# A change to a kernel

A Trainium2 kernel in Tile for eight cores. Each change is traced through the code before it is run; then its result is given, and at the end why.

## The inputs

From the reference program:

~~~python
kernel_name = 'mk_prb_d1_jaxref_r8_639fe7'
~~~

The reference program's inputs, by name, type and shape, before any split over the cores:

~~~text
L0_attn_x: bfloat16 [32, 256, 128]
L0_attn_W_el: bfloat16 [128, 24]
L0_attn_b_el: bfloat16 [24]
L0_attn_W_le: bfloat16 [24, 128]
L0_attn_b_le: bfloat16 [128]
L0_ffn_router_w: bfloat16 [8, 128]
L0_ffn_w1: bfloat16 [8, 512, 128]
L0_ffn_b1: bfloat16 [8, 512]
L0_ffn_w2: bfloat16 [8, 128, 512]
L0_ffn_b2: bfloat16 [8, 128]
~~~

## The kernel

This version passes the check below. Lines that stand in the diff are not repeated here, as marked.

~~~python
import numpy as np
import ml_dtypes
import concourse.bass as bass
from concourse import mybir
from concourse.libnrt import (
    TRN2_NUM_CORES_PER_NODE,
    PhysicalAddress,
    get_dma_mask_from_physical,
    logical_to_physical_core_id,
)
F32 = mybir.dt.float32
BF16 = mybir.dt.bfloat16
ALU = mybir.AluOpType
ACTF = mybir.ActivationFunctionType
AX = mybir.AxisListType
ENG = mybir.EngineType
P = 128
NC = 8
E = 8
J = 8
CHUNKS = [(0, 4), (4, 2), (6, 2)]
U = 3
C = 128
NODE = TRN2_NUM_CORES_PER_NODE
_A = np.array([[1, 1, 1, 0, 1, 1, 1, 0, 0, 0, 1, 1], [1, 1, 0, 1, 1, 1, 0, 0, 0, 1, 1, 0], [1, 0, 1, 1, 1, 0, 0, 0, 1, 1, 0, 1], [0, 1, 1, 1, 0, 0, 0, 1, 1, 0, 1, 1], [0, 0, 0, 0, 1, 1, 1, 1, 1, 1, 1, 1], [1, 1, 1, 1, 0, 0, 0, 0, 0, 0, 0, 0], [0, 0, 0, 0, 1, 1, 1, 1, 0, 0, 0, 0], [1, 1, 0, 0, 1, 1, 0, 0, 1, 1, 0, 0], [1, 0, 1, 0, 1, 0, 1, 0, 1, 0, 1, 0], [0, 1, 0, 1, 0, 1, 0, 1, 0, 1, 0, 1], [1, 0, 0, 1, 1, 0, 0, 1, 1, 0, 0, 1], [0, 1, 1, 0, 0, 1, 1, 0, 0, 1, 1, 0]], dtype=np.float32)
# ... lines 26 to 57 stand in the diff
    H = np.concatenate([_A.T, np.eye(12, dtype=np.float32)], axis=1)
    for g in range(4):
        for jj in range(12):
            for i in range(24):
                out[i * 4 + g, 1, jj * 4 + g] = H[jj, i]
            for i in range(12):
                out[jj * 4 + g, 2, i * 4 + g] = 1.0
    return out.astype(ml_dtypes.bfloat16)
def kernel(tc, ins, outs):
    nc = tc.nc
    ins = {k: v[tuple(slice(None) for _ in v.shape)] for k, v in ins.items()}
    x = ins["L0_attn_x"]
    w_el, b_el = ins["L0_attn_W_el"], ins["L0_attn_b_el"]
    w_le, b_le = ins["L0_attn_W_le"], ins["L0_attn_b_le"]
    rw, w1, b1 = ins["L0_ffn_router_w"], ins["L0_ffn_w1"], ins["L0_ffn_b1"]
# ... lines 73 to 109 stand in the diff
        bel = const.tile([1, 24], BF16, name="bel")
# ... lines 111 to 147 stand in the diff
            load[k] += cs if k == "s" else cv
# ... lines 149 to 354 stand in the diff
            opened.add(c)
        def base(c):
            j0, n = CHUNKS[c]
            for q in range(n):
                j = j0 + q
                acc_mm(c, q, xnT[c][:, q * P : q * P + P], Cm[:])
                acc_mm(c, q, corr[:, (j % 2) * P : (j % 2) * P + P], wlg[:, j // 2, :])
                acc_mm(c, q, GT[:], b2g[:, j, :])
# ... lines 363 to 372 stand in the diff
            pk = 512 // w
            t = ph.tile([P, 512], F32, name="h", tag="h")
            for i in range(pk):
# ... lines 376 to 382 stand in the diff
        def ffn2(e, c, q, hs, y, last):
            w = CHUNKS[c][1] * P
            pk = 512 // w
            for k in range(4):
                o = (k % pk) * w + q * P
                lhsT, rhs = hs[k // pk][:, o : o + P], W2T[e][:, k, :]
                if y is None:
                    acc_mm(c, q, lhsT, rhs, last and k == 3)
                else:
                    nc.tensor.matmul(y[:, q, :], lhsT=lhsT, rhs=rhs, start=(k == 0), stop=(k == 3))
        def gate(e, c, y):
            j0, n = CHUNKS[c]
            for q in range(n):
                j = j0 + q
                in1 = xs[c][:, q, :] if e == 0 else acc[:, j, :]
                v.scalar_tensor_tensor(out=acc[:, j, :], in0=y[:, q, :], scalar=G[:, j, e : e + 1], in1=in1,
                                       op0=ALU.mult, op1=ALU.add)
                load["v"] += 0.26
# ... lines 401 to 444 stand in the diff
                    xin = gated(*blocks[i + 1])
        out_core = out.flatten_outer_dims().rearrange("(r t) c -> r t c", r=NC)
        rx = [work.tile([P, NC - 1, n, C], BF16, name=f"rx{c}") for c, (_, n) in enumerate(CHUNKS)]
        with tc.collective(replica_groups=[list(range(NC))], shared_outs=[t[:] for t in rx], sems=len(CHUNKS)) as cc:
            for c, (j0, n) in enumerate(CHUNKS):
                dst = out_core[:, j0 * P : (j0 + n) * P, :].rearrange("r (p j) c -> p r j c", j=n)
                for arm in tc.SwitchCoreId([ENG.Pool, ENG.SP], n=4 * NODE):
                    lg = arm.logical
                    rank = lg % NC
                    chip0 = lg - rank
                    phys = [logical_to_physical_core_id(chip0 % NODE + r, arm.node_id_4 & 1, trn_type="TRN2") for r in range(NC)]
                    if rank != 0:
                        pa = PhysicalAddress.from_phys(phys[0])
                        mask = get_dma_mask_from_physical(phys[rank], phys[0])
                        cc.remote_dma(rx[c][:, rank - 1, :, :], ob[c][:], remote_sem=cc.sems[c],
                                      pid=pa.pnc, routing_id=pa.rid, dma_engine_mask=mask)
                    else:
                        if c == 0:
                            cc.wait_entry_barrier(synchronizes=[])
                        m = sum(bin(get_dma_mask_from_physical(phys[r], phys[0])).count("1") for r in range(1, NC))
                        nc.sync.dma_start(out=dst[:, 0], in_=ob[c][:])
                        cc.wait_inc(cc.sems[c], m, acquire=[rx[c][:]])
                        nc.sync.dma_start(out=dst[:, 1:NC], in_=rx[c][:])
~~~

## The check

Each version is built for the chip and then run in the instruction-level simulator with its race detector on. The run must end, and the outputs must be finite and agree with the reference within bounds. A version can fail by a data race, a semaphore race, a deadlock, NaN or inf, wrong values, a read of memory that it has not written, or a refusal by the build. The simulator fills memory that was never written with NaN and refuses most reads of bytes that still belong to an earlier tile. Tile gives a tile its slot at its first write; tiles of one tag take their slots in the order in which the code first writes them, while other ready work may be reordered; a deadlock over slots is found when the kernel is built. The race detector takes semaphore waits and drains, with what follows from them, as order. Queue order serves between TensorE's matmuls and transposes, except in the row-tile case below; on another engine it does not order a compute instruction's write after an earlier compute instruction's read, whatever the distance. It also counts as data races, when nothing orders them, two engines on one PSUM bank and 32-partition quadrant, reads included; two matmuls from different row tiles of one tiling mode into one bank and quadrant; and two Pool instructions in which different Q7 cores both read or both write the same 16 partitions, the cores being counted from each operand's start partition. A wait on an engine's compute instruction covers its earlier compute instructions. Most reads of SBUF or PSUM bytes last written under another tensor's name are refused, padding included.

## Change 1, to the kernel above

~~~diff
--- before.py
+++ after.py
@@ -26,32 +26,32 @@
 def input_shard_spec():
     return {}
 def _const_f32():
+    out = np.zeros((128, 117), np.float64)
+    ka = np.abs(np.fft.fftfreq(128)).astype(np.float32).astype(np.float64) + 1e-8
+    out[:, 0] = -0.5 * ka
+    out[:, 1] = -0.1 * ka * ka
+    out[:, 2] = np.pi - ka
+    out[:, 3] = np.pi / 2 + ka
+    lx = np.log(np.array([2.0, 4.0, 8.0, 16.0, 32.0]))
+    n = 5.0
+    den = n * np.sum(lx * lx) - np.sum(lx) ** 2
+    out[:, 4:9] = -(n * lx - np.sum(lx)) / den
+    out[:, 9:17] = np.arange(8)
+    for g in range(4):
+        out[g:96:4, 17 + g] = 1.0
+    for j in range(8):
+        out[j:64:8, 21 + j] = 1.0
+    flat = np.arange(8)[None, :] * 128 + np.arange(128)[:, None]
+    for i, size in enumerate((4, 16, 64, 256, 1024)):
+        out[:, 29 + 8 * i : 37 + 8 * i] = (flat < size) / size
+        out[:, 69 + 8 * i : 77 + 8 * i] = flat < size
+    out[:8, 109:117] = np.eye(8)
+    return out.astype(np.float32)
+def _const_cas():
     k = np.arange(128)
     ang = 2 * np.pi * np.outer(k, k) / 128
     cas = np.cos(ang) + np.sin(ang)
-    out = np.zeros((128, 296), np.float64)
-    out[:, 0:128] = cas
-    out[:, 128:256] = cas - cas[:, 0:1]
-    ka = np.abs(np.fft.fftfreq(128)).astype(np.float32).astype(np.float64) + 1e-8
-    out[:, 256] = -0.5 * ka
-    out[:, 257] = -0.1 * ka * ka
-    out[:, 258] = np.pi - ka
-    out[:, 259] = np.pi / 2 + ka
-    lx = np.log(np.array([2.0, 4.0, 8.0, 16.0, 32.0]))
-    n = 5.0
-    den = n * np.sum(lx * lx) - np.sum(lx) ** 2
-    out[:, 260:265] = -(n * lx - np.sum(lx)) / den
-    out[:, 265:273] = 8.0 - np.arange(8)
-    for g in range(4):
-        out[g:96:4, 273 + g] = 1.0
-    for j in range(8):
-        out[j:64:8, 277 + j] = 1.0
-    rows = [1, 1, 1, 2, 8]
-    size = [4, 16, 64, 256, 1024]
-    for i in range(5):
-        out[: rows[i], 285 + i] = 1.0 / size[i]
-        out[: rows[i], 290 + i] = 1.0
-    return out.astype(np.float32)
+    return np.concatenate([cas, cas - cas[:, 0:1]], axis=1).astype(np.float32)
 def _const_bf16():
     out = np.zeros((128, 3, 128), np.float32)
     out[:, 0, :] = np.eye(128)
@@ -73,37 +73,32 @@
     w2, b2 = ins["L0_ffn_w2"], ins["L0_ffn_b2"]
     out = outs[0][:, :, :]
     cf_d = nc.inline_tensor(_const_f32(), "ecc_cf")
+    cs_d = nc.inline_tensor(_const_cas(), "ecc_cas")
     cb_d = nc.inline_tensor(_const_bf16(), "ecc_cb")
     v = nc.vector
+    a = nc.scalar
     import contextlib
     with contextlib.ExitStack() as st:
         const = st.enter_context(tc.tile_pool(name="const", bufs=1))
         work = st.enter_context(tc.tile_pool(name="work", bufs=1))
-        hpool = st.enter_context(tc.tile_pool(name="hpool", bufs=10))
+        hpool = st.enter_context(tc.tile_pool(name="hpool", bufs=12))
         xpool = st.enter_context(tc.tile_pool(name="xpool", bufs=4))
         dram = st.enter_context(tc.tile_pool(name="dram", bufs=1, space=bass.MemoryType.DRAM))
         ph = st.enter_context(tc.tile_pool(name="ph", bufs=4, space=bass.MemoryType.PSUM))
         py = st.enter_context(tc.tile_pool(name="py", bufs=2, space=bass.MemoryType.PSUM))
         pm = st.enter_context(tc.tile_pool(name="pm", bufs=2, space=bass.MemoryType.PSUM))
+        st.enter_context(tc.manual_schedule(engines={ENG.PE, ENG.DVE, ENG.Activation, ENG.Pool, ENG.SP}))
         def misc(shape, dt):
             return pm.tile(shape, dt, tag="m", name="m")
-        x_core = x.flatten_outer_dims().rearrange("(r t) c -> r t c", r=NC)
-        xs = []
-        pid = nc.sync.partition_id()
-        for c, (j0, n) in enumerate(CHUNKS):
-            t = work.tile([P, n, C], BF16, name=f"xs{c}")
-            nc.sync.dma_start(
-                out=t[:],
-                in_=x_core[bass.ds(pid, 1), j0 * P : (j0 + n) * P, :].rearrange("r (p j) c -> (r p) j c", j=n),
-            )
-            xs.append(t)
         xh = work.tile([8, C], BF16, name="xh")
-        cf = const.tile([P, 296], F32, name="cf")
+        cf = const.tile([P, 117], F32, name="cf")
+        cas = const.tile([P, 256], F32, name="cas")
         cb = const.tile([P, 3, P], BF16, name="cb")
-        W1n = [work.tile([P, 4, C], BF16, name=f"w1n{e}") for e in range(E)]
+        W1n = work.tile([P, E, 4, C], BF16, name="w1n")
+        W2n = work.tile([P, E, 512], BF16, name="w2n")
         W1p = [work.tile([P, 4, C], BF16, name=f"w1p{e}") for e in range(E)]
-        W2n = [work.tile([P, 512], BF16, name=f"w2n{e}") for e in range(E)]
-        w1v = w1.rearrange("e (p k) c -> e p k c", k=4)
+        w1v = w1.rearrange("e (p k) c -> p e k c", k=4)
+        w2v = w2.rearrange("e c f -> c e f")
         b1b = const.tile([P, E, 4], BF16, name="b1b")
         rwT = const.tile([P, E], BF16, name="rwT")
         wel = const.tile([P, 24], BF16, name="wel")
@@ -111,37 +106,43 @@
         ble = const.tile([1, C], BF16, name="ble")
         wle = const.tile([P, C], BF16, name="wle")
         b2r = const.tile([64, C], BF16, name="b2r")
-        def load_w(e, eng):
-            eng.dma_start(out=W1n[e][:], in_=w1v[e])
-            eng.dma_start(out=W2n[e][:], in_=w2[e])
+        x_core = x.flatten_outer_dims().rearrange("(r t) c -> r t c", r=NC)
+        xa = work.tile([P, 4, C], BF16, name="xa")
+        xb = work.tile([P, 2, 2, C], BF16, name="xb")
+        xs = [xa[:], xb[:, 0], xb[:, 1]]
+        xtile = lambda j: xa[:, j, :] if j < 4 else xb[:, (j - 4) // 2, j % 2, :]
         with nc.allow_non_contiguous_dma(reason="small strided loads"):
-            nc.scalar.dma_start(out=cb[:], in_=cb_d[:, :, :])
-            load_w(0, nc.scalar)
-            nc.gpsimd.dma_start(out=b1b[:], in_=b1.rearrange("e (p k) -> p e k", k=4))
-            nc.gpsimd.dma_start(out=rwT[:], in_=rw.rearrange("e c -> c e"))
+            a.dma_start(out=cb[:], in_=cb_d[:, :, :])
+            a.dma_start(out=W1n[:, 0], in_=w1v[:, 0])
+            a.dma_start(out=b1b[:], in_=b1.rearrange("e (p k) -> p e k", k=4))
+            pid = nc.sync.partition_id()
+            nc.sync.dma_start(
+                out=xa[:], in_=x_core[bass.ds(pid, 1), 0:512, :].rearrange("r (p j) c -> (r p) j c", j=4)
+            )
+            nc.sync.dma_start(
+                out=xb[:], in_=x_core[bass.ds(pid, 1), 512:1024, :].rearrange("r (h p j) c -> p (r h) j c", h=2, j=2)
+            )
+            a.dma_start(out=W2n[:, 0], in_=w2v[:, 0])
+            nc.sync.dma_start(out=rwT[:], in_=rw.rearrange("e c -> c e"))
+            nc.sync.dma_start(out=cf[:], in_=cf_d[:, :])
+            for e0, e1 in ((1, 2), (2, 4), (4, 6), (6, 8)):
+                nc.sync.dma_start(out=W1n[:, e0:e1], in_=w1v[:, e0:e1])
+                nc.sync.dma_start(out=W2n[:, e0:e1], in_=w2v[:, e0:e1])
+            nc.sync.dma_start(out=cas[:], in_=cs_d[:, :])
             nc.gpsimd.dma_start(out=xh[:], in_=x[0, 0:8, :])
-            load_w(1, nc.sync)
-            load_w(2, nc.sync)
-            nc.sync.dma_start(out=cf[:], in_=cf_d[:, :])
-            nc.gpsimd.dma_start(out=wel[:], in_=w_el[:, :])
-            nc.gpsimd.dma_start(out=bel[:], in_=b_el.unsqueeze(0))
-            nc.gpsimd.dma_start(out=ble[:], in_=b_le.unsqueeze(0))
-            nc.gpsimd.memset(wle[:], 0.0)
-            nc.gpsimd.dma_start(out=wle[0:96, :], in_=w_le.unsqueeze(1).broadcast_to([24, 4, C]))
-            nc.gpsimd.dma_start(out=b2r[:], in_=b2.unsqueeze(1).broadcast_to([E, 8, C]))
-            for e in range(3, E):
-                load_w(e, nc.sync)
         ident = cb[:, 0, :]
-        code = cf[:, 265:273]
-        ones_f = const.tile([8, P], F32, name="ones_f")
+        ones_f = const.tile([P, P], F32, name="ones_f")
         ones_b = const.tile([P, P], BF16, name="ones_b")
         epsT = const.tile([P, 1], F32, name="epsT")
         XN = work.tile([P, J, C], BF16, name="XN")
+        v.memset(ones_b[:], 1.0)
         v.memset(epsT[:], 1e-5)
         v.memset(XN[:, :, 0:1], 1.0)
         v.memset(ones_f[:], 1.0)
-        v.memset(ones_b[:], 1.0)
-        nc.scalar.preload_act_table_set("natural_log_exp_and_others")
+        a.preload_act_table_set("natural_log_exp_and_others")
+        warm = ph.tile([P, 512], F32, name="h", tag="h")
+        for i in range(24):
+            nc.tensor.matmul(warm[:, 0:128], lhsT=ones_b[:], rhs=ones_b[:], start=True, stop=True)
         load = {"s": 0.0, "v": 0.0}
         def pick(cs, cv):
             k = "s" if load["s"] + cs <= load["v"] + cv else "v"
@@ -149,206 +150,258 @@
             return k
         def copy(dst, src, k):
             if k == "s":
-                nc.scalar.copy(dst, src)
+                a.copy(dst, src)
             else:
                 v.tensor_copy(dst, src)
+        W1T, W2T = {}, {}
+        def shift_w(e, eng):
+            eng.tensor_tensor(out=W1p[e][:, :, 1:C], in0=W1n[:, e, :, 1:C],
+                              in1=W1n[:, e, :, 0:1].broadcast_to([P, 4, C - 1]), op=ALU.subtract)
+            eng.tensor_copy(W1p[e][:, :, 0:1], b1b[:, e, :].unsqueeze(2))
+        def transposes(t, o, src):
+            for k in range(4):
+                nc.tensor.transpose(t[:, o + k, :], src(k), ident)
+        def prep_w(e, ev=None):
+            t = misc([P, 8, P], BF16)
+            transposes(t, 4, lambda k: W2n[:, e, :].rearrange("c (p k) -> c k p", k=4)[:, k, :])
+            transposes(t, 0, lambda k: W1p[e][:, k, :])
+            wt = work.tile([P, 8, P], BF16, name=f"wt{e}")
+            copy(wt[:], t[:], ev or pick(0.9, 0.6))
+            W1T[e], W2T[e] = wt[:, 0:4, :], wt[:, 4:8, :]
         mv = work.tile([P, J, 2], F32, name="mv")
         rstd = work.tile([P, J], F32, name="rstd")
-        xnT = [work.tile([P, n * P], BF16, name=f"xnT{c}") for c, (_, n) in enumerate(CHUNKS)]
-        xT = [work.tile([P, n * P], BF16, name=f"xT{c}") for c, (_, n) in enumerate(CHUNKS)]
-        def raw_transpose(c):
-            j0, n = CHUNKS[c]
-            t = misc([P, n, P], BF16)
-            for j in range(n):
-                nc.tensor.transpose(t[:, j, :], xs[c][:, j, :], ident)
-            nc.scalar.copy(xT[c][:], t[:].rearrange("p j t -> p (j t)"))
-        def layernorm(c):
-            j0, n = CHUNKS[c]
-            for j in range(n):
-                stt = work.tile([P, 6], F32, name="bnst", tag="bnst", bufs=4)
-                v.bn_stats(stt[:], xs[c][:, j, :])
-                v.bn_aggr(mv[:, j0 + j, :], stt[:])
-            r = rstd[:, j0 : j0 + n]
-            nc.scalar.activation(r, mv[:, j0 : j0 + n, 1], ACTF.Ln, bias=epsT[:], scale=1.0)
-            nc.scalar.activation(r, r, ACTF.Exp, scale=-0.5)
-            t = misc([P, n, P], BF16)
-            for j in range(n):
-                v.tensor_scalar(
-                    out=XN[:, j0 + j, 1:C], in0=xs[c][:, j, 1:C], scalar1=mv[:, j0 + j, 0:1],
-                    scalar2=rstd[:, j0 + j : j0 + j + 1], op0=ALU.subtract, op1=ALU.mult,
-                )
-                nc.tensor.transpose(t[:, j, :], XN[:, j0 + j, :], ident)
-            v.tensor_copy(xnT[c][:], t[:].rearrange("p j t -> p (j t)"))
-        W1T, W2T = {}, {}
-        def shift_w(e, eng):
-            eng.tensor_tensor(out=W1p[e][:, :, 1:C], in0=W1n[e][:, :, 1:C],
-                              in1=W1n[e][:, :, 0:1].broadcast_to([P, 4, C - 1]), op=ALU.subtract)
-            eng.tensor_copy(W1p[e][:, :, 0:1], b1b[:, e, :].unsqueeze(2))
-        def prep_w(e, ev):
-            t = misc([P, 8, P], BF16)
-            for k in range(4):
-                nc.tensor.transpose(t[:, 4 + k, :], W2n[e][:].rearrange("c (p k) -> c k p", k=4)[:, k, :], ident)
-            for k in range(4):
-                nc.tensor.transpose(t[:, k, :], W1p[e][:, k, :], ident)
-            wt = work.tile([P, 8, P], BF16, name=f"wt{e}")
-            copy(wt[:], t[:], ev)
-            W1T[e], W2T[e] = wt[:, 0:4, :], wt[:, 4:8, :]
+        xnTh = [work.tile([P, 512], BF16, name=f"xnT{h}") for h in range(2)]
+        xTh = [work.tile([P, 512], BF16, name=f"xT{h}") for h in range(2)]
+        xnT = [xnTh[0][:], xnTh[1][:, 0:256], xnTh[1][:, 256:512]]
+        st6 = work.tile([P, J + 1, 6], F32, name="st6")
+        mvh = work.tile([8, 2], F32, name="mvh")
+        rh = work.tile([8, 1], F32, name="rh")
+        s8 = work.tile([8, C], F32, name="s8")
+        def raw_transpose(h):
+            t = misc([P, 4, P], BF16)
+            transposes(t, 0, lambda k: xtile(4 * h + k))
+            return t
+        def stats(js):
+            for j in js:
+                v.bn_stats(st6[:, j, :], xtile(j))
+            for j in js:
+                v.bn_aggr(mv[:, j, :], st6[:, j, :])
+        def rs(dst, var, eps):
+            a.activation(dst, var, ACTF.Ln, bias=eps, scale=1.0)
+            a.activation(dst, dst, ACTF.Exp, scale=-0.5)
+        def normalize(j):
+            v.tensor_scalar(out=XN[:, j, 1:C], in0=xtile(j)[:, 1:C], scalar1=mv[:, j, 0:1],
+                            scalar2=rstd[:, j : j + 1], op0=ALU.subtract, op1=ALU.mult)
+        B = [P, J, E]
+        rt = misc([P, 72], F32)
         shift_w(0, v)
-        raw_transpose(0)
-        layernorm(0)
-        prep_w(0, "s")
-        raw_transpose(1)
-        raw_transpose(2)
-        layernorm(1)
-        layernorm(2)
+        tw = ph.tile([P, 8, P], BF16, name="h", tag="h")
+        wt0 = work.tile([P, 8, P], BF16, name="wt0")
+        W1T[0], W2T[0] = wt0[:, 0:4, :], wt0[:, 4:8, :]
+        transposes(tw, 4, lambda k: W2n[:, 0, :].rearrange("c (p k) -> c k p", k=4)[:, k, :])
+        transposes(tw, 0, lambda k: W1p[0][:, k, :])
+        tr = ph.tile([P, 4, P], BF16, name="h", tag="h")
+        transposes(tr, 0, lambda k: xtile(k))
+        a.copy(wt0[:], tw[:])
+        stats(range(4))
+        a.copy(xTh[0][:], tr[:].rearrange("p j t -> p (j t)"))
+        tr1 = ph.tile([P, 4, P], BF16, name="h", tag="h")
+        transposes(tr1, 0, lambda k: xtile(4 + k))
+        rs(rstd[:, 0:4], mv[:, 0:4, 1], epsT[:])
+        v.bn_stats(st6[0:8, J, :], xh[:])
+        v.bn_aggr(mvh[:], st6[0:8, J, :])
+        a.copy(xTh[1][:], tr1[:].rearrange("p j t -> p (j t)"))
+        stats((4, 5))
+        rs(rh[:], mvh[:, 1:2], epsT[0:8, :])
+        nc.tensor.matmul(rt[:, 64:72], lhsT=ones_b[:], rhs=rwT[:], start=True, stop=True)
+        for j in range(J):
+            nc.tensor.matmul(rt[:, 8 * j : 8 * j + 8], lhsT=xTh[j // 4][:, (j % 4) * P : (j % 4) * P + P],
+                             rhs=rwT[:], start=True, stop=True)
         for e in range(1, E):
-            shift_w(e, v if e < 3 else nc.gpsimd)
+            shift_w(e, nc.gpsimd)
+        tn = misc([P, 4, P], BF16)
+        for j in range(4):
+            normalize(j)
+            nc.tensor.transpose(tn[:, j, :], XN[:, j, :], ident)
+        v.tensor_scalar(out=s8[:], in0=xh[:], scalar1=mvh[:, 0:1], scalar2=rh[:], op0=ALU.subtract, op1=ALU.mult)
+        v.tensor_copy(xnTh[0][:], tn[:].rearrange("p j t -> p (j t)"))
+        stats((6, 7))
+        rs(rstd[:, 4:8], mv[:, 4:8, 1], epsT[:])
         acc = work.tile([P, J, C], F32, name="acc")
         ob = [work.tile([P, n, C], BF16, name=f"ob{c}") for c, (_, n) in enumerate(CHUNKS)]
-        G = work.tile([P, J, E], F32, name="G")
+        G = work.tile(B, F32, name="G")
         GT = work.tile([64, P], BF16, name="GT")
         gd = dram.tile([E, J * P], BF16, name="gd")
-        gB = [work.tile([P, E - U, n * P], BF16, name=f"gB{c}") for c, (_, n) in enumerate(CHUNKS)]
+        gBh = [work.tile([P, E - U, 512], BF16, name=f"gB{h}") for h in range(2)]
+        gB = [gBh[0][:], gBh[1][:, :, 0:256], gBh[1][:, :, 256:512]]
+        Cm = work.tile([P, P], BF16, name="Cm")
+        CWg = work.tile([P, 4, P], BF16, name="CWg")
+        welf = const.tile([P, 24], F32, name="welf")
+        corr = work.tile([P, 256], BF16, name="corr")
+        wlg = const.tile([P, 4, C], BF16, name="wlg")
+        b2g = const.tile([64, J, C], BF16, name="b2g")
+        with nc.allow_non_contiguous_dma(reason="small strided loads"):
+            nc.gpsimd.dma_start(out=wel[:], in_=w_el[:, :])
+            nc.gpsimd.dma_start(out=bel[:], in_=b_el.unsqueeze(0))
+            nc.gpsimd.dma_start(out=ble[:], in_=b_le.unsqueeze(0))
+            nc.gpsimd.memset(wle[:], 0.0)
+            nc.gpsimd.dma_start(out=wle[0:96, :], in_=w_le.unsqueeze(1).broadcast_to([24, 4, C]))
+            nc.gpsimd.dma_start(out=b2r[:], in_=b2.unsqueeze(1).broadcast_to([E, 8, C]))
+        nc.gpsimd.memset(CWg[:], 0.0)
+        nc.gpsimd.tensor_copy(welf[:], wel[:])
+        nc.gpsimd.tensor_tensor(out=wlg[:], in0=wle[:].unsqueeze(1).broadcast_to([P, 4, C]),
+                                in1=cf[:, 17:21].unsqueeze(2).broadcast_to([P, 4, C]), op=ALU.mult)
+        nc.gpsimd.tensor_tensor(out=b2g[:], in0=b2r[:].unsqueeze(1).broadcast_to([64, J, C]),
+                                in1=cf[0:64, 21:29].unsqueeze(2).broadcast_to([64, J, C]), op=ALU.mult)
+        def second_half():
+            t = misc([P, 4, P], BF16)
+            for j in range(4, 8):
+                normalize(j)
+                nc.tensor.transpose(t[:, j - 4, :], XN[:, j, :], ident)
+                yield 0.23
+            v.tensor_copy(xnTh[1][:], t[:].rearrange("p j t -> p (j t)"))
+            yield 0.33
         def router():
-            t = misc([P, 72], F32)
-            nc.tensor.matmul(t[:, 64:72], lhsT=ones_b[:], rhs=rwT[:], start=True, stop=True)
-            for c, (j0, n) in enumerate(CHUNKS):
-                for j in range(n):
-                    nc.tensor.matmul(t[:, 8 * (j0 + j) : 8 * (j0 + j) + 8], lhsT=xT[c][:, j * P : j * P + P],
-                                     rhs=rwT[:], start=True, stop=True)
-            raw = work.tile([P, 72], F32, name="raw")
-            v.tensor_copy(raw[:], t[:])
-            rawv = raw[:, 0:64].rearrange("p (j e) -> p j e", e=E)
-            B = [P, J, E]
             L = work.tile(B, F32, name="L")
             S = work.tile([P, J], F32, name="S")
             T1 = work.tile(B, F32, name="T1")
             OH = work.tile(B, F32, name="OH")
             EX = work.tile(B, F32, name="EX")
             Z = work.tile([P, J], F32, name="Z")
-            bj = lambda a: a.unsqueeze(1).broadcast_to(B)
-            be = lambda a: a.unsqueeze(2).broadcast_to(B)
-            v.tensor_tensor(out=T1[:], in0=be(mv[:, :, 0]), in1=bj(raw[:, 64:72]), op=ALU.mult)
-            v.tensor_tensor(out=L[:], in0=rawv, in1=T1[:], op=ALU.subtract)
-            v.tensor_tensor(out=L[:], in0=L[:], in1=be(rstd[:]), op=ALU.mult)
-            v.tensor_reduce(out=S[:], in_=L[:], axis=AX.X, op=ALU.max)
-            v.tensor_tensor(out=L[:], in0=L[:], in1=be(S[:]), op=ALU.subtract)
-            nc.scalar.activation(EX[:], L[:], ACTF.Exp)
-            v.scalar_tensor_tensor(out=T1[:], in0=L[:], scalar=0.0, in1=bj(code), op0=ALU.is_equal, op1=ALU.mult)
-            v.tensor_reduce(out=S[:], in_=T1[:], axis=AX.X, op=ALU.max)
-            v.tensor_tensor(out=OH[:], in0=bj(code), in1=be(S[:]), op=ALU.is_equal)
-            v.scalar_tensor_tensor(out=L[:], in0=OH[:], scalar=-1e30, in1=L[:], op0=ALU.mult, op1=ALU.add)
-            v.tensor_reduce(out=S[:], in_=L[:], axis=AX.X, op=ALU.max)
-            v.tensor_tensor(out=T1[:], in0=L[:], in1=be(S[:]), op=ALU.is_equal)
-            v.tensor_tensor(out=T1[:], in0=T1[:], in1=bj(code), op=ALU.mult)
-            v.tensor_reduce(out=S[:], in_=T1[:], axis=AX.X, op=ALU.max)
-            v.tensor_tensor(out=T1[:], in0=bj(code), in1=be(S[:]), op=ALU.is_equal)
-            v.tensor_tensor(out=OH[:], in0=OH[:], in1=T1[:], op=ALU.add)
+            M8 = work.tile(B, F32, name="M8")
+            IX = work.tile(B, mybir.dt.uint16, name="IX")
+            bj = lambda t: t.unsqueeze(1).broadcast_to(B)
+            be = lambda t: t.unsqueeze(2).broadcast_to(B)
+            v.tensor_tensor(out=T1[:], in0=bj(rt[:, 64:72]), in1=be(mv[:, :, 0]), op=ALU.mult)
+            yield 0.26
+            v.tensor_tensor(out=L[:], in0=rt[:, 0:64].rearrange("p (j e) -> p j e", e=E), in1=T1[:], op=ALU.subtract)
+            yield 0.26
+            for j in range(J):
+                v.max(M8[:, j, :], L[:, j, :])
+            yield 0.6
+            v.tensor_tensor(out=T1[:], in0=L[:], in1=be(M8[:, :, 0]), op=ALU.subtract)
+            for j in range(J):
+                v.max_index(IX[:, j, :], M8[:, j, :], L[:, j, :])
+                if j == 3:
+                    v.tensor_tensor(out=T1[:], in0=T1[:], in1=be(rstd[:]), op=ALU.mult)
+            a.activation(EX[:], T1[:], ACTF.Exp)
+            yield 1.2
+            v.tensor_tensor(out=OH[:], in0=bj(cf[:, 9:17]), in1=be(IX[:, :, 0]), op=ALU.is_equal)
+            v.tensor_tensor(out=L[:], in0=bj(cf[:, 9:17]), in1=be(IX[:, :, 1]), op=ALU.is_equal)
             v.tensor_reduce(out=Z[:], in_=EX[:], axis=AX.X, op=ALU.add)
+            v.tensor_tensor(out=OH[:], in0=OH[:], in1=L[:], op=ALU.add)
+            yield 0.6
             v.tensor_tensor(out=EX[:], in0=EX[:], in1=OH[:], op=ALU.mult)
+            yield 0.26
             v.tensor_reduce(out=S[:], in_=EX[:], axis=AX.X, op=ALU.add)
+            yield 0.26
             v.scalar_tensor_tensor(out=S[:], in0=Z[:], scalar=1e-9, in1=S[:], op0=ALU.mult, op1=ALU.add)
+            yield 0.2
             v.reciprocal(S[:], S[:])
+            yield 0.25
             v.tensor_tensor(out=G[:], in0=EX[:], in1=be(S[:]), op=ALU.mult)
             gb = work.tile([P, E, J], BF16, name="gb")
             v.tensor_copy(gb[:], G[:].rearrange("p j e -> p e j"))
+            yield 0.5
+            yield 0.3
             t2 = misc([64, P], BF16)
             nc.tensor.transpose(t2[:], gb[:].rearrange("p e j -> p (e j)"), ident)
             v.tensor_copy(GT[:], t2[:])
             nc.sync.dma_start(out=gd[:].rearrange("e (j p) -> (e j) p", j=J), in_=GT[:])
-            j0, n = CHUNKS[0]
             for e0, e1 in ((U, U + 1), (U + 1, E)):
-                nc.sync.dma_start(out=gB[0][:, e0 - U : e1 - U, :],
-                                  in_=gd[e0:e1, 0 : n * P].unsqueeze(0).broadcast_to([P, e1 - e0, n * P]))
-            for c in (1, 2):
-                j0, n = CHUNKS[c]
-                nc.sync.dma_start(out=gB[c][:], in_=gd[U:E, j0 * P : (j0 + n) * P].unsqueeze(0).broadcast_to([P, E - U, n * P]))
-        Cm = work.tile([P, P], BF16, name="Cm")
-        CWg = work.tile([P, 4, P], BF16, name="CWg")
-        welf = const.tile([P, 24], F32, name="welf")
+                for h in range(2):
+                    nc.sync.dma_start(out=gBh[h][:, e0 - U : e1 - U, :],
+                                      in_=gd[e0:e1, h * 512 : h * 512 + 512].unsqueeze(0).broadcast_to([P, e1 - e0, 512]))
+            yield 0.3
         def fractal():
-            st6 = work.tile([8, 6], F32, name="st6")
-            mvh = work.tile([8, 2], F32, name="mvh")
-            rh = work.tile([8, 1], F32, name="rh")
-            s = work.tile([8, C], F32, name="s")
-            S5 = work.tile([8, 5], F32, name="S5")
-            junk = work.tile([8, C], F32, name="junk")
-            cnt = work.tile([8, 5], F32, name="cnt")
-            v.bn_stats(st6[:], xh[:])
-            v.bn_aggr(mvh[:], st6[:])
-            nc.scalar.activation(rh[:], mvh[:, 1:2], ACTF.Ln, bias=epsT[0:8, :], scale=1.0)
-            nc.scalar.activation(rh[:], rh[:], ACTF.Exp, scale=-0.5)
-            v.tensor_scalar(out=s[:], in0=xh[:], scalar1=mvh[:, 0:1], scalar2=rh[:], op0=ALU.subtract, op1=ALU.mult)
-            width = [4, 16, 64, 128, 128]
-            for i, n in enumerate(width):
-                v.tensor_reduce(out=S5[:, i : i + 1], in_=s[:, 0:n], axis=AX.X, op=ALU.add)
-            v.tensor_tensor(out=S5[:], in0=S5[:], in1=cf[0:8, 285:290], op=ALU.mult)
-            t = misc([P, 16], F32)
-            nc.tensor.matmul(t[0:8, 0:5], lhsT=ones_f[:, 0:8], rhs=S5[:], start=True, stop=True)
-            mean = work.tile([8, 5], F32, name="mean")
-            v.tensor_copy(mean[:], t[0:8, 0:5])
-            for i, n in enumerate(width):
-                v.tensor_scalar(out=junk[:, 0:n], in0=s[:, 0:n], scalar1=mean[:, i : i + 1], scalar2=0.0,
-                                op0=ALU.is_gt, op1=ALU.add, accum_out=cnt[:, i : i + 1])
-            v.tensor_tensor(out=cnt[:], in0=cnt[:], in1=cf[0:8, 290:295], op=ALU.mult)
-            t2 = misc([P, 16], F32)
-            nc.tensor.matmul(t2[:, 0:5], lhsT=ones_f[:], rhs=cnt[:], start=True, stop=True)
+            D5 = [P, 5, 8]
+            b5 = lambda t: t.unsqueeze(1).broadcast_to(D5)
+            sT = work.tile([P, 8], F32, name="sT")
+            pr = work.tile(D5, F32, name="pr")
+            mean = work.tile([P, 5], F32, name="mean")
             ly = work.tile([P, 5], F32, name="ly")
             D = work.tile([P, 1], F32, name="D")
             wd = work.tile([P, 1], F32, name="wd")
             ar = work.tile([P, 2], F32, name="ar")
-            v.tensor_scalar_max(ly[:], t2[:, 0:5], 1.0)
-            nc.scalar.activation(ly[:], ly[:], ACTF.Ln)
-            v.tensor_tensor(out=ly[:], in0=ly[:], in1=cf[:, 260:265], op=ALU.mult)
+            t = misc([P, 512], F32)
+            nc.tensor.matmul(t[:, 0:8], lhsT=s8[:], rhs=cf[0:8, 109:117], start=True, stop=True)
+            v.tensor_copy(sT[:], t[:, 0:8])
+            yield 0.26
+            v.tensor_tensor(out=pr[:], in0=b5(sT[:]), in1=cf[:, 29:69].rearrange("p (i r) -> p i r", r=8), op=ALU.mult)
+            yield 0.5
+            nc.tensor.matmul(t[:, 64:104], lhsT=ones_f[:], rhs=pr[:].rearrange("p i r -> p (i r)"), start=True, stop=True)
+            yield 0.2
+            v.tensor_reduce(out=mean[:], in_=t[:, 64:104].rearrange("p (i r) -> p i r", r=8), axis=AX.X, op=ALU.add)
+            yield 0.26
+            v.tensor_tensor(out=pr[:], in0=b5(sT[:]), in1=mean[:].unsqueeze(2).broadcast_to(D5), op=ALU.is_gt)
+            yield 0.26
+            v.tensor_tensor(out=pr[:], in0=pr[:], in1=cf[:, 69:109].rearrange("p (i r) -> p i r", r=8), op=ALU.mult)
+            yield 0.5
+            nc.tensor.matmul(t[:, 128:168], lhsT=ones_f[:], rhs=pr[:].rearrange("p i r -> p (i r)"), start=True, stop=True)
+            yield 0.2
+            v.tensor_reduce(out=ly[:], in_=t[:, 128:168].rearrange("p (i r) -> p i r", r=8), axis=AX.X, op=ALU.add)
+            yield 0.2
+            v.tensor_scalar_max(ly[:], ly[:], 1.0)
+            yield 0.2
+            a.activation(ly[:], ly[:], ACTF.Ln)
+            yield 0.5
+            v.tensor_tensor(out=ly[:], in0=ly[:], in1=cf[:, 4:9], op=ALU.mult)
+            yield 0.2
             v.tensor_reduce(out=D[:], in_=ly[:], axis=AX.X, op=ALU.add)
+            yield 0.2
             v.tensor_scalar(out=D[:], in0=D[:], scalar1=1.0, scalar2=2.0, op0=ALU.max, op1=ALU.min)
+            yield 0.2
             v.tensor_scalar(out=wd[:], in0=D[:], scalar1=0.2, scalar2=1.0, op0=ALU.mult, op1=ALU.add)
+            v.scalar_tensor_tensor(out=ar[:], in0=cf[:, 0:2], scalar=D[:], in1=cf[:, 2:4], op0=ALU.mult, op1=ALU.add)
+            yield 0.26
             v.tensor_tensor(out=wd[:], in0=wd[:], in1=D[:], op=ALU.mult)
-            v.scalar_tensor_tensor(out=ar[:], in0=cf[:, 256:258], scalar=D[:], in1=cf[:, 258:260], op0=ALU.mult, op1=ALU.add)
+            yield 0.2
             v.tensor_scalar(out=ar[:], in0=ar[:], scalar1=wd[:], scalar2=None, op0=ALU.subtract)
-            nc.scalar.activation(ar[:], ar[:], ACTF.Sin)
+            yield 0.2
+            a.activation(ar[:], ar[:], ACTF.Sin)
+            load["s"] += 1.3
+            nc.tensor.matmul(t[:, 256:280], lhsT=cas[:, 0:128], rhs=welf[:], start=True, stop=True)
+            yield 1.5
             f = work.tile([P, 1], F32, name="f")
             v.tensor_tensor(out=f[:], in0=ar[:, 0:1], in1=ar[:, 1:2], op=ALU.mult)
-            tu = misc([P, 24], F32)
-            nc.tensor.matmul(tu[:], lhsT=cf[:, 0:128], rhs=welf[:], start=True, stop=True)
+            yield 0.2
             vv = work.tile([P, 24], F32, name="vv")
-            v.tensor_scalar(out=vv[:], in0=tu[:], scalar1=f[:], scalar2=1.0 / 128, op0=ALU.mult, op1=ALU.mult)
+            v.tensor_scalar(out=vv[:], in0=t[:, 256:280], scalar1=f[:], scalar2=1.0 / 128, op0=ALU.mult, op1=ALU.mult)
             cs = work.tile([P, P], F32, name="cs")
-            v.tensor_scalar(out=cs[:], in0=cf[:, 0:128], scalar1=f[:], scalar2=1.0 / 128, op0=ALU.mult, op1=ALU.mult)
-            t4 = misc([P, 24], F32)
-            nc.tensor.matmul(t4[:], lhsT=cf[:, 128:256], rhs=vv[:], start=True, stop=False)
-            nc.tensor.matmul(t4[:], lhsT=ident[0:1, :], rhs=bel[:], start=False, stop=True)
+            v.tensor_scalar(out=cs[:], in0=cas[:, 0:128], scalar1=f[:], scalar2=1.0 / 128, op0=ALU.mult, op1=ALU.mult)
+            yield 0.6
+            t4 = misc([P, 160], F32)
+            nc.tensor.matmul(t4[:, 128:152], lhsT=cas[:, 128:256], rhs=vv[:], start=True, stop=False)
+            nc.tensor.matmul(t4[:, 128:152], lhsT=ident[0:1, :], rhs=bel[:], start=False, stop=True)
+            nc.tensor.matmul(t4[:, 0:128], lhsT=cas[:, 128:256], rhs=cs[:], start=True, stop=False)
+            nc.tensor.matmul(t4[:, 0:128], lhsT=ident[0:1, :], rhs=ble[:], start=False, stop=True)
+            yield 0.4
             for g in range(4):
-                v.tensor_copy(CWg[:, g, g:96:4], t4[:])
-            t3 = misc([P, P], F32)
-            nc.tensor.matmul(t3[:], lhsT=cf[:, 128:256], rhs=cs[:], start=True, stop=False)
-            nc.tensor.matmul(t3[:], lhsT=ident[0:1, :], rhs=ble[:], start=False, stop=True)
-            v.tensor_copy(Cm[:], t3[:])
-        corr = work.tile([P, 256], BF16, name="corr")
-        wlg = const.tile([P, 4, C], BF16, name="wlg")
-        b2g = const.tile([64, J, C], BF16, name="b2g")
-        nc.gpsimd.memset(CWg[:], 0.0)
-        nc.gpsimd.tensor_copy(welf[:], wel[:])
-        for g in range(4):
-            nc.gpsimd.tensor_scalar(out=wlg[:, g, :], in0=wle[:], scalar1=cf[:, 273 + g : 274 + g], scalar2=None, op0=ALU.mult)
-        for j in range(J):
-            nc.gpsimd.tensor_scalar(out=b2g[:, j, :], in0=b2r[:], scalar1=cf[0:64, 277 + j : 278 + j], scalar2=None, op0=ALU.mult)
+                v.tensor_copy(CWg[:, g, g:96:4], t4[:, 128:152])
+            v.tensor_copy(Cm[:], t4[:, 0:128])
+            yield 0.6
         def golay():
-            t = misc([P, 256], F32)
-            parts = [xnT[0][:, 0:256], xnT[0][:, 256:512], xnT[1][:], xnT[2][:]]
+            t = misc([P, 512], F32)
+            parts = [xnTh[g // 2][:, (g % 2) * 256 : (g % 2) * 256 + 256] for g in range(4)]
             for g in range(4):
-                nc.tensor.matmul(t[:], lhsT=CWg[:, g, :], rhs=parts[g], start=(g == 0), stop=(g == 3))
+                nc.tensor.matmul(t[:, 0:256], lhsT=CWg[:, g, :], rhs=parts[g], start=(g == 0), stop=(g == 3))
+            yield 0.8
             bits = work.tile([P, 256], BF16, name="bits")
-            v.tensor_scalar(out=bits[:], in0=t[:], scalar1=0.0, scalar2=None, op0=ALU.is_gt)
-            t2 = misc([P, 256], F32)
-            nc.tensor.matmul(t2[:], lhsT=cb[:, 1, :], rhs=bits[:], start=True, stop=True)
+            v.tensor_scalar(out=bits[:], in0=t[:, 0:256], scalar1=0.0, scalar2=None, op0=ALU.is_gt)
+            yield 0.6
+            nc.tensor.matmul(t[:, 256:512], lhsT=cb[:, 1, :], rhs=bits[:], start=True, stop=True)
+            yield 0.5
             syn = work.tile([P, 256], BF16, name="syn")
-            v.tensor_scalar(out=syn[:], in0=t2[:], scalar1=0.5, scalar2=None, op0=ALU.is_gt)
+            v.tensor_scalar(out=syn[:], in0=t[:, 256:512], scalar1=0.5, scalar2=None, op0=ALU.is_gt)
+            yield 0.6
             t3 = misc([P, 256], F32)
             nc.tensor.matmul(t3[:], lhsT=cb[:, 2, :], rhs=syn[:], start=True, stop=True)
+            yield 0.5
             fix = work.tile([P, 256], BF16, name="fix")
             v.scalar_tensor_tensor(out=fix[:], in0=t3[:], scalar=3.5, in1=syn[:], op0=ALU.is_le, op1=ALU.mult)
+            yield 0.4
             v.tensor_tensor(out=corr[:], in0=bits[:], in1=fix[:], op=ALU.not_equal)
+            yield 0.3
         yacc, opened = {}, set()
         def acc_mm(c, q, lhsT, rhs, last=False):
             nc.tensor.matmul(yacc[c][:, q, :], lhsT=lhsT, rhs=rhs, start=c not in opened, stop=last, skip_group_check=True)
@@ -363,10 +416,10 @@
         def gated(e, c):
             if e < U:
                 return xnT[c]
+            w = CHUNKS[c][1] * P
             xg = xpool.tile([P, 512], BF16, name="xg", tag="xg")
-            w = CHUNKS[c][1] * P
-            v.tensor_tensor(out=xg[:, 0:w], in0=xnT[c][:], in1=gB[c][:, e - U, :], op=ALU.mult)
-            load["v"] += 0.4 * w / 512
+            v.tensor_tensor(out=xg[:, 0:w], in0=xnT[c], in1=gB[c][:, e - U, :], op=ALU.mult)
+            load["v"] += 0.34 * w / 512
             return xg
         def ffn1(e, c, u, xin):
             w = CHUNKS[c][1] * P
@@ -376,7 +429,7 @@
                 nc.tensor.matmul(t[:, i * w : i * w + w], lhsT=W1T[e][:, u * pk + i, :], rhs=xin[:, 0:w], start=True, stop=True)
             hs = hpool.tile([P, 512], BF16, name="hs", tag="hs")
             if pick(0.48, 0.6) == "s":
-                nc.scalar.activation(hs[:], t[:], ACTF.Relu)
+                a.activation(hs[:], t[:], ACTF.Relu)
             else:
                 v.tensor_scalar_max(hs[:], t[:], 0.0)
             return hs
@@ -401,44 +454,53 @@
         def finish_chunk(c):
             j0, n = CHUNKS[c]
             v.tensor_tensor(out=ob[c][:], in0=yacc[c][:], in1=acc[:, j0 : j0 + n, :], op=ALU.add)
-        blocks = [(e, c) for c in range(len(CHUNKS)) for e in range(E)]
-        load["v"] = 6.0
+        def background():
+            yield from second_half()
+            yield from router()
+            yield from fractal()
+            yield from golay()
+        bg = background()
+        credit = 0.0
+        def pump(t):
+            nonlocal credit
+            credit += t
+            while credit > 0:
+                d = next(bg, None)
+                if d is None:
+                    credit = 0.0
+                    return
+                credit -= d
+                load["v"] += 0.6 * d
+        blocks = [(e, c) for e in range(E) for c in (0, 1)] + [(e, 2) for e in range(E)]
         prev = None
         xin = gated(*blocks[0])
         for i, b in enumerate(blocks + [None]):
-            cur = []
-            y = None
+            cur, y, qs = [], None, []
             if prev is not None:
                 pe, pc, phs = prev
                 pn = CHUNKS[pc][1]
+                qs = list(range(pn))
                 if pe < U:
                     y = py.tile([P, pn, C], F32, name="y", tag="y")
                 elif pe == U:
                     yacc[pc] = py.tile([P, pn, C], F32, name="y", tag="y")
-                    if pc > 0:
-                        base(pc)
-                if pc == 0 and pe == E - 1:
-                    base(0)
+                    if pc == 2:
+                        base(2)
+                if pc < 2 and pe == E - 1:
+                    base(pc)
             steps = 0 if b is None else CHUNKS[b[1]][1]
-            qs = list(range(pn)) if prev is not None else []
+            if b is not None and b[1] == 0 and b[0] + 1 < E:
+                prep_w(b[0] + 1, "s" if b[0] == 0 else None)
             for k in range(max(steps, len(qs))):
                 if k < steps:
                     cur.append(ffn1(b[0], b[1], k, xin))
                 if k < len(qs):
                     ffn2(pe, pc, qs[k], phs, y, pe == E - 1)
+                pump(0.5)
             if y is not None:
                 gate(pe, pc, y)
             if prev is not None and pe == E - 1:
                 finish_chunk(pc)
-            if i == 0:
-                prep_w(1, "v")
-                router()
-                prep_w(2, "s")
-                fractal()
-            elif i + 2 < E:
-                prep_w(i + 2, "v" if i % 2 else "s")
-            if i == 2:
-                golay()
             if b is not None:
                 prev = (b[0], b[1], cur)
                 if i + 1 < len(blocks):
~~~

### Trace

1. The hunks in order.
   - Constants: `cf` becomes 117 columns wide, and the cas matrices move to `cas` (256 columns).
   - Pools and loads: `hpool` has 12 buffers, and `manual_schedule` covers five engines. `W1n` and `W2n` become single tiles, x arrives in `xa` and `xb`, and the DMAs move between queues. 24 warm-up matmuls go to a `ph` tile.
   - Prologue: the transposes into `tw`, `tr` and `tr1` go through tag `h`, `rt` stays open in tag `m`, and the statistics split into three `stats` calls.
   - `second_half`, `router`, `fractal` and `golay` become generators. The router uses `max`/`max_index`, and `gBh` replaces `gB`.
   - `gated` and `ffn1`: renames and a load estimate.
   - Main loop: blocks interleave chunks 0 and 1 per expert, `pump(0.5)` advances the generators, and the inline `router()`, `fractal()` and `golay()` calls are removed.

2. Constant columns. `cf[:, 0:4]` holds the ka terms, 4:9 the slopes, 9:17 the expert numbers, 17:21 and 21:29 the masks, 29:69 and 69:109 the five size masks, and 109:117 the 8x8 identity. The readers `cf[:, 4:9]`, `cf[:, 9:17]`, `cf[0:64, 21:29]` and `cf[0:8, 109:117]` agree, and all columns come from one DMA. Closed.

3. x layout. `xb` takes token 512 + 256h + 2p + j. The output view for chunk 1 is `(p j)` with j=2 from row 512, and chunk 2 starts at row 768. These match h=0 and h=1. Both halves of `xb` are written before `stats((4, 5))`. The views `xa[:]` and `xb[:, 0]` are taken before the write, but the accesses themselves follow the DMA. Closed.

4. PSUM space. `ph` has 4 slots, `py` 2 and `pm` 2, each one 2 KiB bank: 8 banks in all. `tw` is 8*128*2 = 2048 bytes, which fits. `warm`, `tw`, `tr` and `tr1` fill four slots, and the latter three are evacuated by the ACT copies that follow. Closed.

5. Does the long-lived `rt` exhaust tag `m`? `tn` is read by `v.tensor_copy(xnTh[0][:], ...)` in the prologue, so its slot returns. `prep_w(1, "s")` takes it and its copy is emitted at once, then `second_half` takes it. The next claimant is `prep_w(2)` at i=2. The pump count therefore matters.

6. Pump by hand, with `credit` starting at 0 and a generator segment running while credit is positive. Block 0 is (0,0): `steps` = 4, `qs` empty, so 4 trips.
   - Trip 1: 0.5, three yields of 0.23, leaving -0.19.
   - Trip 2: 0.31, then 0.23 and 0.33, leaving -0.25. `second_half` has emitted its last copy.
   - Trip 3: 0.25, the T1 product (0.26), leaving -0.01.
   - Trip 4: 0.49, the L subtraction (0.26) and the `v.max` group (0.6), leaving -0.37.

   `rt` has its last reader by the end of i=0 and both `m` slots come free before `prep_w(2)`. The slot suspicion closes.

7. Block i=1 is (0,1): `steps` = 2 and `qs` = 4 entries from the previous block (0,0), so 4 trips.
   - Trip 5: 0.13, the `max_index` and `EX` segment (1.2), leaving -1.07.
   - Trip 6: -0.57. Trip 7: -0.07. Neither runs a segment.
   - Trip 8: 0.43, the `OH`, `Z` segment (0.6), leaving -0.17.

   After eight trips 4.0 of credit has been given. The segment with `v.tensor_tensor(out=G[:], in0=EX[:], in1=be(S[:]), op=ALU.mult)` follows yields summing to 1.25 + 0.26 + 0.26 + 0.6 + 1.2 + 0.6 + 0.26 + 0.26 + 0.2 + 0.25 = 5.14. It is reached only at trip 11, when 5.5 has been given, which is the third trip of i=2.

8. Who reads `G` first? At i=1, `prev` is (0, 0, hs). Since `pe < U` (0 < 3), `y` is a `py` tile, and after the k loop `if y is not None: gate(pe, pc, y)` runs. `gate` issues `v.scalar_tensor_tensor(... scalar=G[:, j, e : e + 1] ...)` for j = 0 to 3. That is at the end of i=1, after trip 8 and before trip 11.

   Is there an earlier writer of `G`? The tile is created as `G = work.tile(B, F32, name="G")`, and its only write is the router line. No memset or DMA names it. In the kernel before the change, `router()` ran whole under `if i == 0`, ahead of the first gate; that call has been removed.

   Could dependency tracking repair the order? Dependencies come from the order in which the instructions are traced. A read traced ahead of the write makes the later write wait for the read, not the reverse. With `manual_schedule` listing DVE, the vector stream also appears to keep the written order. So the gate for (0,0) takes its scalar from a tile with no prior write. Followed to failure.

9. Later trips, briefly. In i=2 trip 9 runs two segments to -0.19, trip 10 two to -0.14, trip 11 writes `G`, and trip 12 writes `GT` and issues the `gd` and `gBh` DMAs. The first `gB` reader is `gated(3, 0)`, called at the end of i=5, so it is later than the writes. `gate(0, 1)` at the end of i=2 sees a written `G`. Only the first gate, chunk 0 with e=0, is early.

10. Does base read `corr` or `Cm` too early? `fractal` costs 7.64 and `golay` 3.7. From i=3, at 2.0 per block, both finish near i=8. The first `base(0)` is at i=15. Closed.

11. The remaining places.
    - `py`: `yacc[0]` and `yacc[1]` hold both slots from i=7 and i=8 until `finish_chunk` at i=15 and i=16; the next `y` is at i=17. No cycle.
    - `hs`: at most 8 live against 12 buffers.
    - `t4`: the group in 128:152 is complete before the second `start=True` clears the bank's bits. The Trainium skill's PSUM page says that such a clear leaves data alone, so the first group's sums survive.
    - `T1` and `L` take one PSUM operand each, as that page requires of VectorE.
    - Pool operands all start at partition 0.

12. Weighing. The read of `G` in the first gate is certain on every schedule, because it follows from the trace order and fixed credit numbers. The bytes of `G` have never been written then, so the build or the simulator meets a read of unwritten memory. No earlier fault was found. The forecast is a read of memory that was never written.

Verdict before the run: it reads memory that it has not written, or goes out of bounds (chance of passing: 4 in 100).

### Result

The version read memory that it had not written, or went out of bounds.

~~~text
concourse.bass_interp.WorkerFailure: Worker process crashed during simulation: 1 (exit code 1), 2 (exit code 1), 3 (exit code 1), 4 (exit code 1), 5 (exit code 1), 6 (exit code 1), 7 (exit code 1), 8 (exit code 1)
Worker 1 raised RuntimeError: Attempt to read data for sbuf tensor G_294 (id: 48) accessed memory that's uninitialized
(The other workers' errors are in this exception's `raised`, and on stderr.)
~~~

## Trying a fix

Steps 7 and 8 found it: the message's `G_294` is `G`, read by the first gate after trip 8, while its write waits until the credit given exceeds 5.14. `pump(0.5)` set the rate. The repair tried here is to trace that write by trip 8, without another inline router.

~~~diff
--- before.py
+++ after.py
@@ -497,5 +497,5 @@
                 if k < len(qs):
                     ffn2(pe, pc, qs[k], phs, y, pe == E - 1)
-                pump(0.5)
+                pump(0.7 if i < 2 else 0.5)
             if y is not None:
                 gate(pe, pc, y)
~~~

Eight trips at 0.7 give 5.6, above 5.14, so the segment that writes `G` is traced on trip 8, before the first gate. `second_half` still ends within block 0 and `rt` has its last reader there, so tag `m` keeps a free slot for `prep_w(2)`. Later segments move earlier by at most 1.6 of credit, and their inputs are written in the prologue or earlier segments. The remaining risk is a fault that the early crash hid, such as a race or wrong values. Chance of passing: 82 in 100.

The patched version passed the check.

The run confirms that `G` is traced as written before its first reader, with no second fault showing; the patched version was not run on a chip. The patch cures the order and keeps the generators. It gives up the even spacing of background work in blocks 0 and 1. Nothing guards `gate` itself: the margin is 5.6 against 5.14, so 0.46 more in the costs yielded before that write, or one trip fewer, would bring the fault back.

## Why change 1 failed

The deciding rule is the check's: no read of memory that has not been written. Before the change the inline `router()` under `if i == 0` protected the gate, since it was traced whole ahead of block 1. The credit numbers alone replaced it.

A chip would be harmed too (not run): tracing the read first makes no wait on the later write, so expert 0's gate on chunk 0 would take leftover SBUF bytes.

The trace in hindsight. The forecast was right, by the real cause. Step 8 decided it, on the credit count of steps 6 and 7, which recounts.

The other sums also recount: 5.14 before `G`, 7.64 for `fractal`, 3.7 for `golay`, the last segment in i=8, `base(0)` at i=15. The live `hs` tiles peak at 6, within step 11's bound. In the patched version the last segment comes in i=7, as 17.6 has been given by trip 32 and 17.28 precedes it.

Step 8's "appears to keep the written order" is a guess about `manual_schedule`; the finding does not need it. The result settles that the read met unwritten bytes; the message does not name the reading instruction, but the code leaves only the (0,0) gate, since the copy into `gb` and every later gate are traced after the write.

To carry over. When whole calls become generators advanced by a credit, add the yielded costs up to each write and compare them with the credit given before its first reader is traced. A consumer with no guard of its own depends on those numbers alone.
